# A change to a kernel

A Trainium2 kernel in raw Bass. Each change is traced through the code before it is run; then its result is given, and at the end why.

## The inputs

The reference program's inputs, by name, type and shape:

~~~text
x: float32 [6250, 256]
src: int32 [100000]
dst: int32 [100000]
L0_gnn_W: float32 [256, 256]
L0_gnn_a_l: float32 [1, 4, 64]
L0_gnn_a_r: float32 [1, 4, 64]
L0_ffn_W_gat: float32 [256, 16]
L0_ffn_att_src: float32 [4, 4]
L0_ffn_att_dst: float32 [4, 4]
L0_ffn_b_gat: float32 [16]
L0_ffn_ln_gamma: float32 [16]
L0_ffn_ln_beta: float32 [16]
L0_ffn_W1: float32 [4, 256, 512]
L0_ffn_b1: float32 [4, 512]
L0_ffn_W2: float32 [4, 512, 256]
L0_ffn_b2: float32 [4, 256]
L0_ffn_edge_index: int32 [2, 131072]
~~~

## The kernel

This version passes the check below. Parts that the changes do not touch are left out, as marked.

~~~python
import numpy as np
from contextlib import ExitStack
import concourse.bass as bass
from concourse import mybir
from concourse.alu_op_type import AluOpType as ALU
F32 = mybir.dt.float32
F16 = mybir.dt.float16
BF16 = mybir.dt.bfloat16
I32 = mybir.dt.int32
ACT = mybir.ActivationFunctionType
AX_X = mybir.AxisListType.X
P = 128
LANE_BITS = 7
# ... lines 14 to 19 left out
ROW_BITS = 13
COL_BITS = 13
# ... lines 22 to 26 left out
    def __init__(self, eng, sem, base=0):
        self.eng, self.sem, self.base, self.n = eng, sem, base, 0
    def step(self, ins):
        ins.then_inc(self.sem, 1)
        self.n += 1
        return self.base + self.n
    def wait(self, value=None):
        self.eng.wait_ge(self.sem, self.base + self.n if value is None else value)
    def enter(self, r, per_round):
        self.before, self.per_round = self.base + self.n, per_round
        self.base, self.n = self.before + r * per_round, 0
    def leave(self, rounds):
        assert self.n == self.per_round, (self.n, self.per_round)
        self.base, self.n = self.before + rounds * self.per_round, 0
class Semaphores:
    def __init__(self, nc):
        self.nc, self.held = nc, []
    def new(self, name):
        self.held.append(self.nc.alloc_semaphore(name))
        return self.held[-1]
# ... lines 47 to 51 left out
SLOTS = 1 << (SLOT_BITS - LANE_BITS)
# ... lines 53 to 71 left out
    whole = buf[:, :]
# ... lines 73 to 75 left out
    runs = runs_of([b for b in src_lay if b not in (a, d, held)], src_lay, dst_lay)
    s_at, d_at = (src_lay[held] * value, dst_lay[held] * value) if fixed else (0, 0)
    sa, da = src_lay[a], dst_lay[a]
    turn, up, down, first, second = [], [], [], 0, da
# ... lines 80 to 82 left out
        first, second = da, 0
# ... lines 84 to 89 left out
SHORT, LONG = 9, SLOT_BITS - 9
class Sort:
    def __init__(self, nc, sems, q, ctx, tag, edges, key_dram, val_dram, n_nodes, c, psum):
        def sb(name, s, dt=F32):
            return ctx.enter_context(nc.sbuf_tensor(f"{tag}_{name}", s, dt))
        def sem(name):
            return sems.new(f"{tag}_{name}")
        self.rows = max(p for p in range(1, P + 1) if edges % p == 0 and edges // p <= SLOTS)
        self.cols = edges // self.rows
        assert edges // self.rows <= SLOTS
        self.key_dram, self.val_dram, self.n_nodes, self.c = key_dram, val_dram, n_nodes, c
        self.key, self.val = sb("key", [self.rows, self.cols], I32), sb("val", [self.rows, self.cols], I32)
        self.buf = [sb("code", [P, SLOTS]), sb("spare", [P, SLOTS])]
        self.half = sb("half", [P, SLOTS // 2])
        self.psum = psum
        self.q, self.s_load, self.s_x = q, sem("load"), sem("x")
        self.s_over, self.s_back, self.s_turned, self.s_half = sem("over"), sem("back"), sem("turned"), sem("half")
# ... lines 107 to 111 left out
        key, val = self.key[:, :], self.val[:, :]
        q = self.q
        q.eng = v
# ... lines 115 to 128 left out
    def short_levels(self, v, levels, after=None):
# ... lines 130 to 184 left out
    def turn_over(self, pe, n):
        pe.wait_ge(self.s_over, n + 1)
        for at in range(8):
# ... lines 188 to 209 left out
class RunIndex:
    def __init__(self, nc, ctx, tag, J, n_tiles):
        def sb(name, s, dt=F32):
            return ctx.enter_context(nc.sbuf_tensor(f"{tag}_{name}", s, dt))
        T = n_tiles
        self.J, self.T = J, T
        self.col, self.newrun = sb("col", [P, J], I32), sb("newrun", [P, J], BF16)
# ... lines 217 to 307 stand in the diff
        q = self.q
        q.eng = v
# ... lines 310 to 321 stand in the diff
        q.step(v.tensor_copy(x.last_row[:, :], self.rowf[:, J - 1:J]))
        do(v.tensor_scalar(x.newrun[:, 1:J], self.same[:, 1:J], -BIG, None, ALU.mult))
        q.step(v.tensor_copy(x.row0_idx[:, :], x.first_row[:, :]))
        do(v.tensor_scalar(self.same[:, :], self.rowf, x.first_row[:, 0:1], None, ALU.is_equal))
        do(v.tensor_reduce(self.n_first, self.same[:, :], AX_X, ALU.add))
        do(v.scalar_tensor_tensor(out=self.fix, in0=c["part_id"][:, 0:1], scalar=float(J), in1=self.n_first,
# ... lines 328 to 336 stand in the diff
        q.wait()
class Spread:
    def __init__(self, nc, sems, q, ctx, tag, runs, own, own_table):
        def sb(name, s, dt=F32):
            return ctx.enter_context(nc.sbuf_tensor(f"{tag}_{name}", s, dt))
        def sem(name):
            return sems.new(f"{tag}_{name}")
        J = runs.J
        self.runs, self.own, self.own_table, self.J, self.q = runs, own, own_table, J, q
        self.starts = nc.dram_tensor(f"{tag}_starts", [P * J, HEADS], F32, kind="Internal").ap()
        self.seed, self.row0 = sb("seed", [P, J, HEADS]), sb("row0", [P, HEADS])
        self.s_clear, self.s_zero = sem("clear"), sem("starts_zero")
        self.s_set, self.s_row0, self.s_seed = sem("starts_set"), sem("row0"), sem("seed")
# ... lines 350 to 358 left out
        g.indirect_dma_start(self.starts, bass.IndirectOffsetOnAxis(ap=self.runs.start_idx[:, t:t + 1], axis=0),
                             self.own[:, t, :], None, bounds_check=P * self.J - 1, oob_is_err=False)\
            .then_inc(self.s_set, 16)
    def first_rows(self, g):
        g.wait_ge(self.s_clear, 2)
        g.indirect_dma_start(self.row0[:, :], None, self.own_table,
                             bass.IndirectOffsetOnAxis(ap=self.runs.row0_idx[:, 0:1], axis=0),
                             bounds_check=self.runs.T * P - 1, oob_is_err=False).then_inc(self.s_row0, 16)
    def sync(self, sp):
        sp.wait_ge(self.s_zero, 16)
        sp.wait_ge(self.s_set, 16 * self.runs.T)
# ... lines 370 to 372 left out
        q.eng = v
# ... lines 374 to 380 left out
class Attend:
    RING = 3
    def __init__(self, nc, top, q, ctx, tag, runs, own_edge, carry, table, D, unit, dve_heads, picked):
        def sb(name, s, dt=F32):
            return ctx.enter_context(nc.sbuf_tensor(f"{tag}_{name}", s, dt))
        def sem(name):
            return top.new(f"{tag}_{name}")
        J, U, W = runs.J, unit, D + 2 * HEADS
        assert J % U == 0
        self.runs, self.own_edge, self.table, self.D, self.U, self.W, self.J = runs, own_edge, table, D, U, W, J
# ... lines 391 to 397 left out
        self.s_rows = [sem(f"rows{i}") for i in range(self.RING)]
# ... lines 399 to 401 left out
    def gpsimd(self, g):
        U, TW = self.U, self.D + HEADS
# ... lines 404 to 411 left out
    def sync(self, sp):
        U = self.U
# ... lines 414 to 424 left out
        q.eng = v
# ... lines 426 to 429 left out
        U, D, F, W, runs, q = self.U, self.D, self.F, self.W, self.runs, self.q
        rows, z = self.ring[u % self.RING], u % self.RING
        high, prior = self.high[u % 2], self.high[1 - u % 2]
        new = runs.newrun[:, u * U:(u + 1) * U]
# ... lines 434 to 440 left out
        q.step(v.scalar_tensor_tensor(out=self.score[:, :, :], in0=self.score[:, :, :], scalar=SLOPE,
                                      in1=self.score[:, :, :], op0=ALU.mult, op1=ALU.max))
# ... lines 443 to 458 left out
        n, step = self.dve_heads, max(1, 1024 // (self.dve_heads * F))
# ... lines 460 to 499 left out
        def sb(name, s, dt=F32):
            return ctx.enter_context(nc.sbuf_tensor(f"pick_{name}", s, dt))
        def sem(name):
            return ctx.enter_context(nc.semaphore(f"pick_{name}"))
        self.units, self.U, self.D, self.T = runs.J // unit, unit, D, runs.T
        self.q, self.runs, self.rows, self.att_dram, self.c = q, runs, rows, att_dram, c
        last = self.units - 1
# ... lines 507 to 509 left out
        self.counts = [sum(many for w, _, many in self.stretches if w == u) for u in range(self.units)]
        self.n, self.chunks = sum(self.counts), len(self.chunk)
        self.early = (last - 1) * self.PER_UNIT
        self.G, S = -(-self.T // self.SPAN), self.SPAN
# ... lines 514 to 516 left out
        self.lane, self.att, self.first = kept[:, n:n + self.G], kept[:, n + self.G:n + self.G + D], sb("first", [P, 16], F16)
        hot = self.G * self.COLS * P // 2
        self.hot = [spare[:, z * hot:(z + 1) * hot].bitcast(BF16).rearrange("p (g e) -> p g e", g=self.G) for z in range(2)]
        at = 2 * hot + 2 * S * D
        self.prod = spare[:, 2 * hot:at].rearrange("p (k d s) -> p k d s", k=2, s=S)
        self.code = spare[:, 0:n]
        self.whole, self.node, self.group, self.step = [spare[:, hot + i * n:hot + (i + 1) * n] for i in range(4)]
        self.codes = [codes, spare[:, at:at + P].bitcast(F16)]
        self.ps_node = ctx.enter_context(nc.psum_tensor("pick_node", [P, 512], F32))
        self.ps_rows = [ctx.enter_context(nc.psum_tensor(f"pick_rows{i}", [P, 512], F32)) for i in range(self.BANKS)]
        self.s_att, self.s_code, self.s_turned, self.s_codes = sem("att"), sem("code"), sem("turned"), sem("codes")
        self.s_table, self.s_node, self.s_hot = sem("table"), sem("node"), sem("hot")
# ... lines 529 to 532 left out
        q, n, U, T, D, S, G = self.q, self.n, self.U, self.T, self.D, self.SPAN, self.G
        q.eng = v
        def do(ins):
            q.step(ins)
            q.wait()
        col = self.runs.col[:, :].rearrange("p (u k) -> p u k", k=U)
        whole, node = self.whole.bitcast(I32), self.node.bitcast(I32)
        for to, shift, mask in ((whole, LANE_BITS, (1 << (COL_BITS - LANE_BITS)) - 1), (node, 0, P - 1)):
# ... lines 541 to 556 left out
        q.step(v.scalar_tensor_tensor(out=self.tile[:, :], in0=self.group, scalar=-float(S), in1=self.tile[:, :],
                                      op0=ALU.mult, op1=ALU.add))
        q.step(v.scalar_tensor_tensor(out=self.code, in0=self.group, scalar=float(P), in1=self.code,
                                      op0=ALU.mult, op1=ALU.add))
        for codes in self.codes:
# ... lines 562 to 564 left out
            q.step(v.tensor_scalar(self.lane[:, g:g + 1], self.c["part_id"][:, :], float(g * P), None, ALU.add))
        q.wait()
        v.sem_inc(self.s_code, 1)
        rest = spare[:, 0:G * D * S].rearrange("p (g d s) -> p g d s", g=G, s=S)
# ... lines 569 to 574 left out
        for part in range(3):
# ... lines 576 to 599 left out
        for i, rows in enumerate((self.ROUND, self.n % self.ROUND)):
# ... lines 601 to 609 left out
        G, per = self.G, self.ROUND // self.COLS
# ... lines 611 to 615 left out
        S, G, D = self.SPAN, self.G, self.D
# ... lines 617 to 624 left out
        G, per, first = self.G, self.ROUND // self.COLS, rounds * (self.ROUND // self.COLS)
# ... lines 626 to 634 left out
    def hots(self, v, chunk):
        v.wait_ge(self.s_node, chunk + 1)
        for g in range(self.G):
            v.tensor_scalar(self.hot[chunk % 2][:, g, :], self.ps_node[:, :], self.lane[:, g:g + 1], None, ALU.is_equal)\
                .then_inc(self.s_hot, 1)
    def vector(self, v, att, chunk):
        q, S, D = self.q, self.SPAN, self.D
        q.eng = v
        if chunk + 1 < self.chunks:
            self.hots(v, chunk + 1)
        u, first, many, i = self.chunk[chunk]
        rows = att.ring[u % att.RING]
        if i == 0 and u >= att.RING:
            v.wait_ge(att.s_stored[u % att.RING], 16 * (u // att.RING))
        tiles = self.c["iota16"][:, 0:S].unsqueeze(1).to_broadcast([P, D, S])
# ... lines 650 to 672 left out
    def __init__(self, nc, top, q, ctx, tag, runs, att, acc, c, space, psum=None, stored=()):
        def sb(name, s, dt=F32):
            return ctx.enter_context(nc.sbuf_tensor(f"{tag}_{name}", s, dt))
        def sem(name):
            return top.new(f"{tag}_{name}")
# ... lines 678 to 722 left out
        def do(ins):
            q.step(ins)
            q.wait()
# ... lines 726 to 790 left out
        def sb(name, s, dt=F32):
            return ctx.enter_context(nc.sbuf_tensor(f"{tag}_{name}", s, dt))
        def sem(name):
            return sems.new(f"{tag}_{name}")
# ... lines 795 to 883 left out
    def __init__(self, nc, sems, q, ctx, c, x_dram, w_dram, own_dram, far_dram, own, table, own_table):
        sb, sem = self.tiles(nc, ctx, sems, "np1", q, c, x_dram, w_dram, own_dram, far_dram, own.shape[1])
        def ps(name):
            return ctx.enter_context(nc.psum_tensor(f"np1_{name}", [P, 512], F32))
        self.own, self.table, self.own_table = own, table, own_table
        self.xnT, self.rows = sb("xnT", [P, 2, self.K, P]), sb("rows", [P, 2, BATCH, self.D + HEADS])
        self.psT, self.psH = [ps(f"psT{i}") for i in range(2)], [ps(f"psH{i}") for i in range(2)]
        self.s_tab, self.s_own = [sem("tab0"), sem("tab1")], sem("own_tab")
# ... lines 892 to 945 left out
    def __init__(self, nc, sems, q, ctx, c, col, x_dram, x_mid, w_dram, own_dram, far_dram, xnT, rows, table, own_table):
        sb, sem = self.tiles(nc, ctx, sems, "mid", q, c, x_dram, w_dram, own_dram, far_dram, col.runs.T)
        def ps(name):
            return ctx.enter_context(nc.psum_tensor(f"mid_{name}", [P, 512], F32))
        self.col, self.acc, self.x_mid = col, col.acc, x_mid
        self.xnT, self.rows, self.table, self.own_table = xnT, rows, table, own_table
        self.recip = sb("recip", [P, self.T, HEADS])
        self.psT, self.psH = [ps(f"psT{i}") for i in range(2)], [ps(f"psH{i}") for i in range(2)]
        self.s_added, self.s_mid, self.s_tab = sem("added"), sem("stored"), sem("table")
# ... lines 955 to 1033 left out
class Experts:
# ... lines 1035 to 1041 left out
        def sb(name, s, dt=F32):
            return ctx.enter_context(nc.sbuf_tensor(f"ffn_{name}", s, dt))
        def sem(name):
            return ctx.enter_context(nc.semaphore(f"ffn_{name}"))
# ... lines 1046 to 1127 left out
    def vector(self, v, r, e):
        E, BT = self.E, self.BT
# ... lines 1130 to 1139 left out
class Mix:
    R = 3
    def __init__(self, nc, ctx, gates, ffn, x, space, x_dram, out_dram):
        E, rows, DIM = ffn.products.shape
        self.T, self.E, self.DIM, self.N = rows // P, E, DIM, out_dram.shape[0]
        self.gate, self.products, self.x_dram, self.out_dram, self.x = gates.gate, ffn.products, x_dram, out_dram, x
        def sem(name):
            return ctx.enter_context(nc.semaphore(f"mix_{name}"))
        B, size = BATCH, BATCH * E * DIM
        self.batches, self.per = self.T // B, E * B
        assert self.T % B == 0
        self.ring = [space[:, z * size:(z + 1) * size].rearrange("p (t e d) -> p t e d", t=B, e=E) for z in range(self.R)]
        self.s_in, self.s_v, self.s_out = sem("in"), sem("v"), sem("out")
        self.s_ring = [sem(f"ring{z}") for z in range(self.R)]
# ... lines 1154 to 1192 left out
def divide(q, v, whole, rest, quotient, spare, d):
    def do(ins):
        q.step(ins)
        q.wait()
    do(v.tensor_scalar(rest, whole, 1.0 / d, None, ALU.mult))
    do(v.tensor_copy(spare, rest))
    do(v.tensor_copy(quotient, spare))
    for op, step in ((ALU.is_lt, -1.0), (ALU.is_ge, 1.0)):
        do(v.scalar_tensor_tensor(out=rest, in0=quotient, scalar=-float(d), in1=whole, op0=ALU.mult, op1=ALU.add))
        do(v.tensor_scalar(rest, rest, 0.0 if step < 0 else float(d), step, op, ALU.mult))
        do(v.tensor_tensor(quotient, quotient, rest, ALU.add))
    do(v.scalar_tensor_tensor(out=rest, in0=quotient, scalar=-float(d), in1=whole, op0=ALU.mult, op1=ALU.add))
LIVE = P - 1
SHORT_ROUNDS, TURNING = 1, 4
GROUPS = 3
WIDE = 33
CHAINS = GROUPS * WIDE
UNIT_STEPS = 30
class ChainIndex:
    def __init__(self, nc, ctx, tag, edges, n_tiles, kept):
        def sb(name, s, dt=F32):
            return ctx.enter_context(nc.sbuf_tensor(f"{tag}_{name}", s, dt))
        self.steps = -(-edges // (LIVE * CHAINS))
        self.M, self.T, self.chunks = self.steps * LIVE, n_tiles, self.steps * CHAINS
        self.slots = self.M * CHAINS
        self.rows = P * self.chunks
        M, T = self.M, n_tiles
        self.col, self.end_lane = sb("col", [P, self.chunks], I32), sb("end_lane", [P, self.chunks], F16)
        self.newrun, self.endrun = sb("newrun", [WIDE, GROUPS, M], BF16), sb("endrun", [WIDE, GROUPS, M], BF16)
# ... lines 1222 to 1228 stand in the diff
        assert x.slots <= P * SLOTS and x.chunks % 2 == 0 and x.chunks // 2 <= 512
        self.index, self.q, self.c, self.flat, self.att = index, q, c, flat, att
# ... lines 1231 to 1233 left out
        slot, spare = att.ring[2][:, :, :].rearrange("p u w -> p (u w)"), att.hot[:, :, :, :].rearrange("p b u l -> p (b u l)")
# ... lines 1235 to 1237 left out
        self.code = ends.bitcast(I32).rearrange("p (g m) -> p g m", g=GROUPS)[:, :, 0:M]
        self.end = ends.rearrange("p (g k l) -> p g k l", g=GROUPS, l=P)
# ... lines 1240 to 1246 stand in the diff
        self.row0 = ctx.enter_context(nc.sbuf_tensor(f"{tag}_row0", [WIDE, GROUPS, HEADS], F32))
# ... lines 1248 to 1254 stand in the diff
        self.s_seed, self.s_filled, self.s_units = sem("seed"), sem("filled"), sem("units")
    def load(self, sp):
# ... lines 1257 to 1263 stand in the diff
    def fill(self, sp):
        x = self.index
# ... lines 1266 to 1275 left out
    def places(self, g):
        g.iota(self.place.rearrange("p (k l) -> p k l", k=self.index.steps), [[0, self.index.steps], [1, LIVE]], base=0,
               channel_multiplier=0, allow_small_or_imprecise_dtypes=True).then_inc(self.s_place, 1)
        g.wait_ge(self.s_col, 1)
    def set_starts(self, g):
# ... lines 1281 to 1285 left out
                .then_inc(self.s_set, 16)
        for n in range(GROUPS):
# ... lines 1288 to 1296 stand in the diff
            q.step(ins)
            q.wait()
        def backwards(ap):
            return bass.AP(ap.tensor, ap.offset + M - 1, [list(ap.ap[0]), [-1, M]])
        q.step(v.memset(x.fix_idx[:, :], NOWHERE))
        q.step(v.memset(x.first_row[:, :], -2.0))
# ... lines 1303 to 1327 stand in the diff
        do(v.tensor_copy(rowf, rowf.bitcast(I32)))
        q.step(v.memset(new[:, :, 0:1], 1.0))
# ... lines 1330 to 1354 left out
        whole, rest, quotient, step = [t[0:CHAINS, 0:1] for t in self.div]
        do(v.tensor_reduce(whole, chain, AX_X, ALU.add))
        do(v.tensor_scalar(whole, whole, 1.0, None, ALU.subtract))
        divide(q, v, whole, rest, quotient, self.div_i[0:CHAINS, 0:1], LIVE)
        do(v.scalar_tensor_tensor(out=step, in0=rest, scalar=float(x.chunks), in1=c["part_id"][0:CHAINS, :],
# ... lines 1360 to 1372 stand in the diff
            q.step(v.tensor_copy(x.end_lane[:, i * half:(i + 1) * half], ps[1][:, i, 0:half]))
        q.wait()
# ... lines 1375 to 1388 left out
    def turn_index(self, pe, which, rows):
        x, ident = self.index, self.c["ident"]
        half = x.chunks // 2
        for k in range(x.steps):
            for g in range(GROUPS):
                at = (k * GROUPS + g) * WIDE
                last = pe.transpose(self.att.psS[which][0:rows.shape[3], at // half, at % half:at % half + WIDE], rows[:, g, k, :],
# ... lines 1396 to 1410 stand in the diff
    SUB, NSUB = 11, 3
    def __init__(self, nc, top, q, ctx, tag, index, carry, table, D, c):
        def sb(name, s, dt=F32):
            return ctx.enter_context(nc.sbuf_tensor(f"{tag}_{name}", s, dt))
        def sem(name):
            return top.new(f"{tag}_{name}")
# ... lines 1417 to 1436 left out
        self.s_rows = [sem(f"rows{z}") for z in range(GROUPS)]
        self.s_stored = [sem(f"stored{z}") for z in range(GROUPS)]
        self.s_tail = [sem(f"tail{z}") for z in range(GROUPS)]
        self.s_own = [sem(f"own{z}") for z in range(GROUPS)]
        self.s_idx, self.s_e, self.s_taken, self.s_drop = sem("idx"), sem("e"), sem("taken"), sem("drop")
        self.s_exp, self.s_back, self.s_iota, self.s_msg = sem("exp"), sem("back"), sem("iota"), sem("msg")
        self.s_sum, self.s_out, self.s_carry = sem("sum"), sem("out"), sem("carry_in")
        self.s_pad_pe, self.s_pad_pool = sem("pad_pe"), sem("pad_pool")
    def gather(self, g, n, z):
        g.wait_ge(self.s_stored[z], n(16, 16))
        g.sem_inc(self.s_pad_pool, 1)
        g.tensor_copy(self.idx[:, z, :], self.index.col[:, bass.ds(n(CHAINS, z * WIDE), WIDE)]).then_inc(self.s_idx, 1)
# ... lines 1449 to 1515 left out
    def weigh(self, a, n, z):
        TW, W = self.TW, self.W
# ... lines 1518 to 1604 left out
    def sb(name, s, dt=F32):
        return ctx.enter_context(nc.sbuf_tensor(f"const_{name}", s, dt))
# ... lines 1607 to 1626 left out
class Gates:
    def __init__(self, nc, ctx, acc, self_rows, own, s_acc, bias_dram, gamma_dram, beta_dram, E, parts, space):
        T, W = acc.shape[1], HEADS * E
        def sb(name, s, dt=F32):
            return ctx.enter_context(nc.sbuf_tensor(f"gate_{name}", s, dt))
        def sem(name):
            return ctx.enter_context(nc.semaphore(f"gate_{name}"))
# ... lines 1634 to 1672 left out
    def vector(self, v, part):
# ... lines 1674 to 1680 left out
        def do(ins):
            q.step(ins)
            q.wait()
# ... lines 1684 to 1740 left out
        v.wait_ge(self.s_exp, part + 1)
# ... lines 1742 to 1746 left out
def gnn_moe_kernel(nc, x_dram, src, dst, W, a_l, a_r, W_gat, att_src, att_dst, b_gat, ln_gamma, ln_beta, W1, b1, W2,
# ... lines 1748 to 1752 left out
    E1, E2 = src.shape[0], edge_index.shape[1]
    J2 = SLOTS
    table1 = nc.dram_tensor("table1", [T * P, TW1], F32, kind="Internal").ap()
    table2 = nc.dram_tensor("table2", [T * P, TW2], F32, kind="Internal").ap()
    own_table1 = nc.dram_tensor("own_table1", [T * P, HEADS], F32, kind="Internal").ap()
    own_table2 = nc.dram_tensor("own_table2", [T * P, HEADS], F32, kind="Internal").ap()
    with ExitStack() as ctx:
        def sb(name, s, dt=F32, where=ctx):
            return where.enter_context(nc.sbuf_tensor(name, s, dt))
        c = make_constants(nc, ctx)
        q = Steps(None, ctx.enter_context(nc.semaphore("vector_steps")))
        sems = Semaphores(nc)
        own = sb("own", [P, T, HEADS])
        runs = RunIndex(nc, ctx, "e2", J2, T)
        kept = [sb("e1_end_idx", [P, T], I32), sb("e1_fix_idx", [P, 1], I32), sb("e1_first_row", [P, 1]), sb("e1_last_row", [P, 1])]
        carry1 = sb("at1_carry", [P, TW1 + HEADS])
        early = ctx.enter_context(ExitStack())
# ... lines 1770 to 1780 stand in the diff
            with nc.Block() as block:
                @block.sync
                def _(sp):
                    order.sync(sp)
                    np1.load(sp)
                    sp.wait_ge(s_far, 1)
                    for a in range(4):
                        sp.dma_start(starts1.rearrange("(a p j) h -> a p (j h)", a=4, p=P)[a], order2.buf[0][:, 0:800])\
                            .then_inc(s_low, 16)
                    np1.store(sp)
                    sp.wait_ge(s_low, 64)
                    sp.wait_ge(order.s_over, 1 + LONG)
                    sp.dma_start(flat.rearrange("(p j) -> p j", p=P), order.out[:, :]).then_inc(s_flat, 16)
                    sp.wait_ge(s_flat, 16)
# ... lines 1795 to 1800 stand in the diff
                        g = k - SHORT + np1.batches - 1
                        if g >= 0:
# ... lines 1803 to 1814 left out
                def _(pe):
                    np1.tensor(pe)
# ... lines 1817 to 1827 stand in the diff
                def _(sp):
                    found.load(sp)
# ... lines 1830 to 1843 left out
                def _(pe):
# ... lines 1845 to 1849 left out
                    with pe.Fori(0, TURNING) as r:
# ... lines 1851 to 1856 left out
                        att.turn_scores(pe, n, 1)
                        att.add_runs(pe, n, 1)
# ... lines 1859 to 1877 stand in the diff
                    for z in range(GROUPS):
                        att.weigh(a, n0, z)
                        att.take_sums(a, n0, z)
                    with a.Fori(0, TURNING) as r:
# ... lines 1882 to 1887 left out
                        att.weigh(a, n, 1)
                        att.take_sums(a, n, 1)
# ... lines 1890 to 1895 stand in the diff
                            att.weigh(a, n, z)
                            att.take_sums(a, n, z)
                @block.vector
                def _(v):
# ... lines 1900 to 1904 left out
                    v.wait_ge(found.s_units, 16 * GROUPS)
# ... lines 1906 to 1910 left out
                    for r in range(TURNING):
# ... lines 1912 to 1923 left out
                        att.weigh_rows(v, n, 2)
# ... lines 1925 to 1931 stand in the diff
                        for z in range(GROUPS):
# ... lines 1933 to 1942 stand in the diff
        sems.clear()
        x1 = nc.dram_tensor("x_mid", [T * P, DIM], F32, kind="Internal").ap()
        with ExitStack() as second:
# ... lines 1946 to 1948 left out
            spread = Spread(nc, sems, q, second, "at2", runs, rows2[:, :, TW2:TW2 + HEADS], own_table2)
            with ExitStack() as stage:
                acc1 = sb("acc1", [P, T, TW1 + HEADS], where=stage)
                col = Collect(nc, sems, q, stage, "co1", chains, att, acc1, c, xnT[:, 0, :])
                mid = Middle(nc, sems, q, stage, c, col, x_dram, x1, W_gat, att_dst, att_src, xnT, rows2, table2, own_table2)
                with nc.Block() as block:
# ... lines 1955 to 1960 left out
                    def _(g):
                        col.fix(g)
                        behind = 4
                        for b in range(mid.batches + behind):
# ... lines 1965 to 1967 left out
                            if b >= behind:
                                g.wait_ge(mid.s_rows, b - behind + 1)
# ... lines 1970 to 2094 left out
~~~

## The check

Each version is built for the chip and then run in the instruction-level simulator with its race detector on. The run must end, and the outputs must be finite and agree with the reference within bounds. A version can fail by a data race, a semaphore race, a deadlock, NaN or inf, wrong values, a read of memory that it has not written, or a refusal by the build. The simulator fills memory that was never written with NaN and refuses most reads of bytes that still belong to an earlier tile.

## Change 1, to the kernel above

~~~diff
--- before.py
+++ after.py
@@ -217,91 +217,119 @@
         self.end_idx, self.start_idx = sb("end_idx", [P, T], I32), sb("start_idx", [P, T], I32)
         self.fix_idx, self.row0_idx = sb("fix_idx", [P, 1], I32), sb("row0_idx", [P, 1], I32)
         self.first_row, self.last_row = sb("first_row", [P, 1]), sb("last_row", [P, 1])
-class CountTiles:
+class RankTiles:
     def __init__(self, nc, ctx, n_tiles, psum):
         def sb(name, s, dt=F32):
-            return ctx.enter_context(nc.sbuf_tensor(f"count_{name}", s, dt))
+            return ctx.enter_context(nc.sbuf_tensor(f"rank_{name}", s, dt))
         T = n_tiles
         self.T, self.psum = T, psum
-        self.lane16, self.tile16 = sb("lane16", [P, SLOTS], F16), sb("tile16", [P, SLOTS], F16)
-        self.hot, self.hot_t = sb("hot", [P, 4, P, Counts.GROUP], F16), sb("hot_t", [P, 4, T, Counts.GROUP], F16)
-        self.count, self.none, self.first, self.last = sb("n", [P, T]), sb("none", [P, T]), sb("first", [P, T]), sb("last", [P, T])
-        self.before_t, self.zero_t = sb("before_t", [P, T]), sb("zero_t", [P, T])
-class Counts:
-    GROUP = 8
-    def __init__(self, sems, q, tag, tiles, J, c):
+        self.past, self.parts = sb("past", [P, T, P], BF16), sb("parts", [P, 2, SLOTS], BF16)
+        self.less, self.one = sb("less", [P, SLOTS // 2], BF16), sb("one", [P, 1], BF16)
+        self.node, self.first_row, self.lane = sb("node", [P, T]), sb("first_row", [P, T]), sb("lane", [P, 1])
+        self.row, self.row_i = sb("row", [P, 1]), sb("row_i", [P, 1], I32)
+        self.n, self.many = sb("n", [P, T, 2]), sb("many", [P, T])
+        self.first, self.last = sb("first", [P, T + 1]), sb("last", [P, T])
+        self.count, self.none, self.before_t = sb("count", [P, T]), sb("none", [P, T]), sb("before_t", [P, T])
+        self.shift, self.corner = sb("shift", [P, P]), sb("corner", [P, P])
+    def constants(self, g, ones, s_const):
+        g.affine_select(out=self.shift[:, :], in_=ones, pattern=[[1, P]], compare_op=ALU.is_equal, fill=0.0, base=1,
+                        channel_multiplier=-1).then_inc(s_const, 1)
+        g.memset(self.corner[:, :], 0.0).then_inc(s_const, 1)
+        g.wait_ge(s_const, 2)
+        g.memset(self.corner[0:1, P - 1:P], 1.0).then_inc(s_const, 1)
+class Ranks:
+    def __init__(self, sems, q, tag, tiles, J, edges, c, iota):
         def sem(name):
             return sems.new(f"{tag}_{name}")
-        self.t, self.q, self.J, self.c = tiles, q, J, c
-        self.ps_count, self.ps_pre = tiles.psum[:, 0:tiles.T], tiles.psum[:, 512:512 + 2 * tiles.T]
-        self.s_codes, self.s_hot, self.s_used = sem("codes"), sem("hot"), sem("hot_used")
-        self.s_count, self.s_pre, self.s_cnt_sb = sem("count"), sem("pre"), sem("cnt_sb")
-    def lanes(self, v, code, itmp):
+        self.t, self.q, self.J, self.H, self.edges, self.c, self.iota = tiles, q, J, J // 2, edges, c, iota
+        self.ps = [tiles.psum[:, i * 512:i * 512 + J // 2] for i in range(2)]
+        self.ps_many, self.ps_next = tiles.psum[:, 0:tiles.T], tiles.psum[:, 512:512 + tiles.T]
+        self.s_parts, self.s_rows, self.s_used = sem("rank_parts"), sem("rank_rows"), sem("rank_used")
+        self.s_many, self.s_first, self.s_next = sem("rank_many"), sem("rank_first"), sem("rank_next")
+    def past(self, v, code):
+        q, t, T, c = self.q, self.t, self.t.T, self.c
+        q.eng = v
+        tile = c["iota16"][:, 0:T]
+        q.step(v.memset(t.one[:, :], 1.0))
+        q.step(v.memset(t.first[:, T:T + 1], float(self.edges)))
+        q.step(v.tensor_scalar(t.lane[:, :], c["part_id"][:, :], float(1 << COL_BITS), None, ALU.mult))
+        q.step(v.tensor_scalar(t.row_i[:, :], code[:, 0:1], ((1 << ROW_BITS) - 1) << COL_BITS, None, ALU.bitwise_and))
+        q.wait()
+        q.step(v.tensor_scalar(t.node[:, :], tile, float(1 << (COL_BITS + LANE_BITS)), t.lane[:, 0:1], ALU.mult, ALU.add))
+        q.step(v.tensor_scalar(t.row[:, :], t.row_i[:, :], 1.0 / (1 << COL_BITS), None, ALU.mult))
+        q.wait()
+        q.step(v.tensor_scalar(t.first_row[:, :], tile, -float(P), t.row[:, 0:1], ALU.mult, ALU.add))
+        q.wait()
+        q.step(v.tensor_tensor(t.past[:, :, :], self.iota.unsqueeze(1).to_broadcast([P, T, P]),
+                               t.first_row[:, :].unsqueeze(2).to_broadcast([P, T, P]), ALU.is_gt))
+    def differences(self, v, code, prior, one, two):
         q, t, J = self.q, self.t, self.J
         q.eng = v
-        def do(ins):
-            q.step(ins)
+        bits = ROW_BITS - LANE_BITS
+        for part, mask in enumerate((((1 << bits) - 1) << (COL_BITS + LANE_BITS), (P - 1) << COL_BITS)):
+            q.step(v.tensor_scalar(one, code, mask, None, ALU.bitwise_and))
+            q.step(v.tensor_scalar(two, prior, mask, None, ALU.bitwise_and))
             q.wait()
-        q.step(v.memset(t.zero_t[:, :], 0.0))
-        do(v.tensor_scalar(itmp, code, COL_BITS, P - 1, ALU.logical_shift_right, ALU.bitwise_and))
-        do(v.tensor_copy(t.lane16[:, 0:J], itmp))
-        do(v.tensor_scalar(itmp, code, COL_BITS + LANE_BITS, (1 << (ROW_BITS - LANE_BITS)) - 1,
-                           ALU.logical_shift_right, ALU.bitwise_and))
-        do(v.tensor_copy(t.tile16[:, 0:J], itmp))
-        v.sem_inc(self.s_codes, 1)
-    def hots(self, v, r, per_round, i):
-        G, t, c = self.GROUP, self.t, self.c
-        v.wait_ge(self.s_used, r * per_round + (i + 1))
-        at = bass.ds(r * (per_round * G) + i * G, G)
-        v.tensor_tensor(t.hot[:, i % 4, :, :], t.lane16[:, at].unsqueeze(1).to_broadcast([P, P, G]),
-                        c["each16"][:, :, :], ALU.is_equal)
-        v.tensor_tensor(t.hot_t[:, i % 4, :, :], t.tile16[:, at].unsqueeze(1).to_broadcast([P, t.T, G]),
-                        c["each16"][:, 0:t.T, :], ALU.is_equal).then_inc(self.s_hot, 1)
+            q.step(v.tensor_tensor(t.parts[:, part, 0:J], one, two, ALU.subtract))
+            q.wait()
+        v.sem_inc(self.s_parts, 1)
+    def begin_rows(self, pe):
+        pe.sem_inc(self.s_used, 2)
+        pe.wait_ge(self.s_parts, 1)
+    def rows(self, pe, at, first, i):
+        t, H = self.t, self.H
+        past = t.past[:, bass.ds(at + i, 1), :].rearrange("p o q -> p (o q)")
+        for half in range(2):
+            pe.wait_ge(self.s_used, first * 2 + (2 * i + half + 1))
+            pe.matmul(self.ps[half], past, t.parts[:, 0, half * H:(half + 1) * H], start=True, stop=False)
+            pe.matmul(self.ps[half], past, t.parts[:, 1, half * H:(half + 1) * H], start=False, stop=True)\
+                .then_inc(self.s_rows, 1)
+    def below(self, v, at, first, i):
+        t, H = self.t, self.H
+        for half in range(2):
+            v.wait_ge(self.s_rows, first * 2 + (2 * i + half + 1))
+            v.tensor_scalar(t.less[:, 0:H], self.ps[half], t.node[:, bass.ds(at + i, 1)], 0.0, ALU.is_lt, ALU.add,
+                            accum_out=t.n[:, bass.ds(at + i, 1), half]).then_inc(self.s_used, 1)
+    def end_rows(self, pe):
+        t, T = self.t, self.t.T
+        pe.wait_ge(self.s_used, 2 * T + 2)
+        for i in range(T):
+            last = pe.matmul(self.ps_many[:, i:i + 1], t.past[:, i, :], t.one[:, :], start=True, stop=True)
+        last.then_inc(self.s_many, 1)
+        pe.wait_ge(self.s_first, 1)
+        pe.matmul(self.ps_next, t.shift[:, :], t.first[:, 0:T], start=True, stop=False)
+        pe.matmul(self.ps_next, t.corner[:, :], t.first[:, 1:T + 1], start=False, stop=True).then_inc(self.s_next, 1)
     def positions(self, v, start_idx):
         t, T, q = self.t, self.t.T, self.q
         q.eng = v
         def do(ins):
             q.step(ins)
             q.wait()
-        v.wait_ge(self.s_count, 1)
-        do(v.tensor_copy(t.count[:, :], self.ps_count))
-        v.sem_inc(self.s_cnt_sb, 1)
-        v.wait_ge(self.s_pre, 1)
-        do(v.tensor_tensor_scan(t.before_t[:, :], t.zero_t[:, :], self.ps_pre[:, T:2 * T], 0.0, ALU.add, ALU.add))
-        do(v.tensor_tensor(t.before_t[:, :], t.before_t[:, :], self.ps_pre[:, T:2 * T], ALU.subtract))
-        do(v.tensor_tensor(t.first[:, :], t.before_t[:, :], self.ps_pre[:, 0:T], ALU.add))
+        v.wait_ge(self.s_used, 2 * T + 2)
+        do(v.tensor_tensor(t.many[:, :], t.n[:, :, 0], t.n[:, :, 1], ALU.add))
+        v.wait_ge(self.s_many, 1)
+        do(v.tensor_scalar(t.before_t[:, :], self.ps_many, 1.0, float(self.J), ALU.subtract, ALU.mult))
+        do(v.tensor_tensor(t.many[:, :], t.many[:, :], t.before_t[:, :], ALU.add))
+        do(v.tensor_scalar(t.first[:, 0:T], t.many[:, :], 0.0, None, ALU.max))
+        v.sem_inc(self.s_first, 1)
+        v.wait_ge(self.s_next, 1)
+        do(v.tensor_tensor(t.count[:, :], self.ps_next, t.first[:, 0:T], ALU.subtract))
         do(v.tensor_scalar(t.none[:, :], t.count[:, :], 0.0, float(NOWHERE), ALU.is_equal, ALU.mult))
-        do(v.tensor_tensor(t.before_t[:, :], t.first[:, :], t.none[:, :], ALU.add))
+        q.step(v.tensor_scalar(t.last[:, :], self.ps_next, 1.0, 0.0, ALU.subtract, ALU.max))
+        do(v.tensor_tensor(t.before_t[:, :], t.first[:, 0:T], t.none[:, :], ALU.add))
         do(v.tensor_copy(start_idx, t.before_t[:, :]))
-    def last_positions(self, v):
-        t, q = self.t, self.q
-        q.step(v.tensor_tensor(t.last[:, :], t.first[:, :], t.count[:, :], ALU.add))
-        q.wait()
-        q.step(v.tensor_scalar(t.last[:, :], t.last[:, :], 1.0, 0.0, ALU.subtract, ALU.max))
-        q.wait()
-    def begin_counts(self, pe):
-        pe.sem_inc(self.s_used, 4)
-        pe.wait_ge(self.s_codes, 1)
-        pe.matmul(self.ps_count, self.c["ones"][:, :], self.t.zero_t[:, :], start=True, stop=False)
-    def counts(self, pe, r, per_round, i):
-        pe.wait_ge(self.s_hot, r * per_round + (i + 1))
-        for k in range(self.GROUP):
-            last = pe.matmul(self.ps_count, self.t.hot[:, i % 4, :, k], self.t.hot_t[:, i % 4, :, k], start=False, stop=False)
-        last.then_inc(self.s_used, 1)
-    def end_counts(self, pe):
-        t, T, c = self.t, self.t.T, self.c
-        pe.matmul(self.ps_count, c["ones"][:, :], t.zero_t[:, :], start=False, stop=True).then_inc(self.s_count, 1)
-        pe.wait_ge(self.s_cnt_sb, 1)
-        pe.matmul(self.ps_pre[:, 0:T], c["before"][:, :], t.count[:, :], start=True, stop=True)
-        pe.matmul(self.ps_pre[:, T:2 * T], c["ones"][:, :], t.count[:, :], start=True, stop=True)\
-            .then_inc(self.s_pre, 1)
 class Runs:
-    def __init__(self, sems, q, tag, index, order, tiles, c):
+    def __init__(self, sems, q, tag, index, order, tiles, c, iota):
         assert index.J == SLOTS and order.rows == P and order.cols == SLOTS
         self.index, self.J, self.q, self.c, self.code = index, index.J, q, c, order.out
         self.itmp, self.rowf, self.same = order.key, order.val[:, :].bitcast(F32), order.buf[1]
         self.fix, self.n_first = tiles.before_t[:, 0:1], tiles.before_t[:, 1:2]
-        self.counts = Counts(sems, q, tag, tiles, index.J, c)
+        self.prior, self.s_prior = order.val[:, :], sems.new(f"{tag}_prior")
+        self.s_sorted, self.sorted = order.s_over, 1 + LONG
+        self.ranks = Ranks(sems, q, tag, tiles, index.J, order.rows * order.cols, c, iota)
+    def load_prior(self, a):
+        a.wait_ge(self.s_sorted, self.sorted)
+        a.dma_start(self.prior[1:P, :].bitcast(F32), self.code[0:P - 1, :]).then_inc(self.s_prior, 16)
     def read(self, v):
         J, c, x = self.J, self.c, self.index
         code = self.code[:, :].bitcast(I32)
@@ -310,12 +338,15 @@
         def do(ins):
             q.step(ins)
             q.wait()
-        self.counts.lanes(v, code, self.itmp[:, :])
+        q.step(v.memset(self.prior[0:1, :], 0))
+        self.ranks.past(v, code)
+        q.step(v.tensor_scalar(x.col[:, :], code, (1 << COL_BITS) - 1, None, ALU.bitwise_and))
+        v.wait_ge(self.s_prior, 16)
+        q.wait()
+        self.ranks.differences(v, code, self.prior, self.itmp[:, :], self.same[:, :].bitcast(I32))
         do(v.tensor_scalar(self.itmp[:, :], code, COL_BITS, (1 << ROW_BITS) - 1,
                            ALU.logical_shift_right, ALU.bitwise_and))
-        q.step(v.tensor_copy(self.rowf, self.itmp[:, :]))
-        q.step(v.tensor_scalar(x.col[:, :], code, (1 << COL_BITS) - 1, None, ALU.bitwise_and))
-        q.wait()
+        do(v.tensor_copy(self.rowf, self.itmp[:, :]))
         do(v.tensor_tensor(self.same[:, 1:J], self.rowf[:, 1:J], self.rowf[:, 0:J - 1], ALU.not_equal))
         q.step(v.memset(x.newrun[:, 0:1], -BIG))
         q.step(v.tensor_copy(x.first_row[:, :], self.rowf[:, 0:1]))
@@ -328,9 +359,8 @@
                                   op0=ALU.mult, op1=ALU.add))
         do(v.tensor_scalar(x.fix_idx[:, :], self.fix, 1.0, None, ALU.subtract))
     def positions(self, v):
-        x, t, q = self.index, self.counts.t, self.q
-        self.counts.positions(v, x.start_idx[:, :])
-        self.counts.last_positions(v)
+        x, t, q = self.index, self.ranks.t, self.q
+        self.ranks.positions(v, x.start_idx[:, :])
         q.step(v.tensor_tensor(t.last[:, :], t.last[:, :], t.none[:, :], ALU.add))
         q.wait()
         q.step(v.tensor_copy(x.end_idx[:, :], t.last[:, :]))
@@ -1222,7 +1252,7 @@
         self.start_idx, self.row0_idx = sb("start_idx", [P, T], I32), sb("row0_idx", [WIDE, GROUPS], I32)
         self.end_idx, self.fix_idx, self.first_row, self.last_row = kept
 class ChainRuns:
-    def __init__(self, nc, sems, q, ctx, tag, index, flat, tiles, att, own, own_table, starts, c):
+    def __init__(self, nc, sems, q, ctx, tag, index, edges, flat, tiles, att, own, own_table, starts, c):
         def sem(name):
             return sems.new(f"{tag}_{name}")
         x, M, K = index, index.M, index.steps
@@ -1240,7 +1270,7 @@
         at += GROUPS * K * P
         self.place, self.by_chain = slot[0:WIDE, at:at + M], slot[0:CHAINS, at + M:at + 2 * M]
         self.tmp = slot[0:WIDE, at + 2 * M:at + 2 * M + GROUPS * K].rearrange("p (g k) -> p g k", g=GROUPS)
-        self.even, self.itmp = spare[:, 0:self.J].bitcast(I32), spare[:, self.J:2 * self.J].bitcast(I32)
+        self.even, self.prior, self.itmp, self.itmp2 = [spare[:, i * self.J:(i + 1) * self.J].bitcast(I32) for i in range(4)]
         self.rowf = spare[0:WIDE, 0:GROUPS * M].rearrange("p (g m) -> p g m", g=GROUPS)
         homes = [slot[0:WIDE, 0:M * HEADS], slot[0:WIDE, M * HEADS:2 * M * HEADS], spare[0:WIDE, 0:M * HEADS]]
         self.seeds = [home.rearrange("p (m h) -> p m h", h=HEADS) for home in homes]
@@ -1248,7 +1278,7 @@
         self.div = [ctx.enter_context(nc.sbuf_tensor(f"{tag}_div{i}", [P, x.T], F32)) for i in range(4)]
         self.div_i = ctx.enter_context(nc.sbuf_tensor(f"{tag}_div_i", [P, x.T], I32))
         self.units = nc.dram_tensor(f"{tag}_own_units", [K, GROUPS, WIDE, LIVE * HEADS], F32, kind="Internal").ap()
-        self.counts = Counts(sems, q, tag, tiles, self.J, c)
+        self.ranks = Ranks(sems, q, tag, tiles, self.J, edges, c, att.iota)
         self.s_code, self.s_even, self.s_chain, self.s_place = sem("code_in"), sem("even_in"), sem("by_chain_in"), sem("place")
         self.s_colf, self.s_turn, self.s_col, self.s_starts = sem("colf"), sem("index_turned"), sem("col"), sem("starts_found")
         self.s_ends, self.s_index, self.s_set, self.s_row0 = sem("ends"), sem("index"), sem("starts_set"), sem("row0")
@@ -1257,7 +1287,9 @@
         x = self.index
         sp.dma_start(self.code, self.flat[0:x.slots].bitcast(I32).rearrange("(g i m) -> i g m", g=GROUPS, i=WIDE))\
             .then_inc(self.s_code, 16)
-        sp.dma_start(self.even, self.flat[0:P * self.J].bitcast(I32).rearrange("(p j) -> p j", p=P)).then_inc(self.s_even, 16)
+        codes = self.flat[0:P * self.J].bitcast(I32).rearrange("(p j) -> p j", p=P)
+        sp.dma_start(self.even, codes).then_inc(self.s_even, 16)
+        sp.dma_start(self.prior[1:P, :], codes[0:P - 1, :]).then_inc(self.s_even, 16)
         sp.dma_start(self.by_chain, self.flat[0:x.slots].rearrange("(p m) -> p m", p=CHAINS)).then_inc(self.s_chain, 16)
     def by_group(self, g):
         return self.starts[g * WIDE * self.index.M:(g + 1) * WIDE * self.index.M, :].rearrange("(i m) h -> i m h", i=WIDE)
@@ -1288,9 +1320,8 @@
             g.indirect_dma_start(self.row0[:, n, :], None, self.own_table,
                                  bass.IndirectOffsetOnAxis(ap=x.row0_idx[:, n:n + 1], axis=0),
                                  bounds_check=x.T * P - 1, oob_is_err=False).then_inc(self.s_row0, 16)
-    COUNT_ROUNDS = 5
     def vector(self, v):
-        x, q, c, counts = self.index, self.q, self.c, self.counts
+        x, q, c, ranks = self.index, self.q, self.c, self.ranks
         M, K = x.M, x.steps
         q.eng = v
         def do(ins):
@@ -1303,25 +1334,26 @@
         q.step(v.memset(x.last_row[:, :], -1.0))
         q.step(v.memset(x.col[96:P, :], 0))
         q.step(v.memset(self.row0[:, :, :], 0.0))
+        q.step(v.memset(self.prior[0:1, :], 0))
         v.wait_ge(self.s_code, 16)
         do(v.tensor_scalar(self.colf.bitcast(I32), self.code, (1 << COL_BITS) - 1, None, ALU.bitwise_and))
         do(v.tensor_copy(self.colf, self.colf.bitcast(I32)))
         v.sem_inc(self.s_colf, 1)
         do(v.tensor_scalar(x.row0_idx[:, :], self.code[:, :, 0], COL_BITS, (1 << ROW_BITS) - 1,
                            ALU.logical_shift_right, ALU.bitwise_and))
-        v.wait_ge(self.s_even, 16)
-        counts.lanes(v, self.even, self.itmp)
+        v.wait_ge(self.s_even, 32)
+        v.wait_ge(self.att.s_iota, 1)
+        ranks.past(v, self.even)
         v.wait_ge(self.s_turn, 1)
         half, ps = x.chunks // 2, self.att.psS
         for i in range(2):
             q.step(v.tensor_copy(x.col[0:LIVE, i * half:(i + 1) * half], ps[0][0:LIVE, i, 0:half]))
         q.wait()
         v.sem_inc(self.s_col, 1)
-        per_round = self.J // counts.GROUP // self.COUNT_ROUNDS
-        with v.Fori(0, self.COUNT_ROUNDS) as r:
-            for i in range(per_round):
-                counts.hots(v, r, per_round, i)
-        counts.positions(v, x.start_idx[:, :])
+        ranks.differences(v, self.even, self.prior, self.itmp, self.itmp2)
+        for t in range(x.T):
+            ranks.below(v, 0, 0, t)
+        ranks.positions(v, x.start_idx[:, :])
         v.sem_inc(self.s_starts, 1)
         rowf, new = self.rowf, self.colf
         do(v.tensor_scalar(rowf.bitcast(I32), self.code, COL_BITS, (1 << ROW_BITS) - 1, ALU.logical_shift_right, ALU.bitwise_and))
@@ -1360,13 +1392,12 @@
                                   op0=ALU.mult, op1=ALU.add))
         do(v.scalar_tensor_tensor(out=step, in0=quotient, scalar=float(CHAINS), in1=step, op0=ALU.mult, op1=ALU.add))
         do(v.tensor_copy(x.fix_idx[0:CHAINS, :], step))
-        counts.last_positions(v)
         whole, quotient, step, lane = [t[:, :] for t in self.div]
-        divide(q, v, counts.t.last[:, :], whole, quotient, self.div_i[:, :], M)
+        divide(q, v, ranks.t.last[:, :], whole, quotient, self.div_i[:, :], M)
         divide(q, v, whole, lane, step, self.div_i[:, :], LIVE)
         do(v.scalar_tensor_tensor(out=step, in0=step, scalar=float(CHAINS), in1=quotient, op0=ALU.mult, op1=ALU.add))
         do(v.scalar_tensor_tensor(out=step, in0=lane, scalar=float(x.chunks), in1=step, op0=ALU.mult, op1=ALU.add))
-        do(v.tensor_tensor(step, step, counts.t.none[:, :], ALU.add))
+        do(v.tensor_tensor(step, step, ranks.t.none[:, :], ALU.add))
         q.step(v.tensor_copy(x.end_idx[:, :], step))
         v.wait_ge(self.s_turn, 2)
         for i in range(2):
@@ -1396,15 +1427,13 @@
                                     ident[0:WIDE, 0:WIDE])
         last.then_inc(self.s_turn, 1)
     def tensor(self, pe):
-        counts = self.counts
+        ranks = self.ranks
         pe.wait_ge(self.s_colf, 1)
         self.turn_index(pe, 0, self.colf.rearrange("p g (k l) -> p g k l", k=self.index.steps))
-        counts.begin_counts(pe)
-        per_round = self.J // counts.GROUP // self.COUNT_ROUNDS
-        with pe.Fori(0, self.COUNT_ROUNDS) as r:
-            for i in range(per_round):
-                counts.counts(pe, r, per_round, i)
-        counts.end_counts(pe)
+        ranks.begin_rows(pe)
+        for t in range(self.index.T):
+            ranks.rows(pe, 0, 0, t)
+        ranks.end_rows(pe)
         pe.wait_ge(self.s_ends, 1)
         self.turn_index(pe, 1, self.end)
 class ChainAttend:
@@ -1770,11 +1799,10 @@
         turned = early.enter_context(nc.psum_tensor("turned", [P, SLOTS], F32))
         chains = ChainIndex(nc, early, "e1", E1, T, kept)
         order2 = Sort(nc, sems, q, early, "e2", E2, edge_index[1], edge_index[0], N, c, turned)
-        tiles = CountTiles(nc, early, T, turned)
-        found2 = Runs(sems, q, "e2", runs, order2, tiles, c)
+        tiles = RankTiles(nc, early, T, turned)
         flat = nc.dram_tensor("e1_flat", [P * SLOTS], F32, kind="Internal").ap()
         starts1 = nc.dram_tensor("e1_starts", [P * 800, HEADS], F32, kind="Internal").ap()
-        s_flat, s_far, s_low = sems.new("flat"), sems.new("far_low"), sems.new("starts_low")
+        s_flat, s_far, s_low, s_const = sems.new("flat"), sems.new("far_low"), sems.new("starts_low"), sems.new("matrices")
         with ExitStack() as stage:
             order = Sort(nc, sems, q, stage, "e1", E1, src, dst, N, c, turned)
             np1 = First(nc, sems, q, stage, c, x_dram, W, a_l, a_r, own, table1, own_table1)
@@ -1795,6 +1823,7 @@
                 @block.gpsimd
                 def _(g):
                     g.memset(order2.buf[0][:, :], -BIG).then_inc(s_far, 1)
+                    tiles.constants(g, c["ones"][:, :], s_const)
                 @block.vector
                 def _(v):
                     def after(k):
@@ -1817,11 +1846,12 @@
                     order.tensor(pe)
         with ExitStack() as stage:
             att = ChainAttend(nc, sems, q, stage, "at1", chains, carry1, table1, D1, c)
-            found = ChainRuns(nc, sems, q, stage, "e1", chains, flat, tiles, att, own, own_table1, starts1, c)
+            found2 = Runs(sems, q, "e2", runs, order2, tiles, c, att.iota)
+            found = ChainRuns(nc, sems, q, stage, "e1", chains, E1, flat, tiles, att, own, own_table1, starts1, c)
             rest = chains.steps - SHORT_ROUNDS - TURNING
-            ahead, per_round = 8, 40
-            shares = [range(0, 7), range(7, 14), range(14, 20), range(20, 27), range(27, 33), range(33, per_round)]
-            assert 2 * TURNING == LONG and (ahead + per_round * rest) * Counts.GROUP == J2
+            ahead, per_round = 1, 16
+            shares = [range(0, 3), range(3, 6), range(6, 9), range(9, 11), range(11, 14), range(14, per_round)]
+            assert 2 * TURNING == LONG and ahead + per_round * rest == T
             n0 = counter(0, 0)
             with nc.Block() as block:
                 @block.sync
@@ -1859,19 +1889,19 @@
                         order2.turn_back(pe, r * 2 + 1)
                         att.turn_scores(pe, n, 2)
                         att.add_runs(pe, n, 2)
-                    found2.counts.begin_counts(pe)
+                    found2.ranks.begin_rows(pe)
                     for i in range(ahead):
-                        found2.counts.counts(pe, 0, 0, i)
+                        found2.ranks.rows(pe, 0, 0, i)
                     with pe.Fori(0, rest) as r:
                         n = counter(r, SHORT_ROUNDS + TURNING)
                         for z in range(GROUPS):
                             att.turn_scores(pe, n, z)
                             for i in shares[2 * z]:
-                                found2.counts.counts(pe, r, per_round, ahead + i)
+                                found2.ranks.rows(pe, r * per_round + ahead, r * per_round + ahead, i)
                             att.add_runs(pe, n, z)
                             for i in shares[2 * z + 1]:
-                                found2.counts.counts(pe, r, per_round, ahead + i)
-                    found2.counts.end_counts(pe)
+                                found2.ranks.rows(pe, r * per_round + ahead, r * per_round + ahead, i)
+                    found2.ranks.end_rows(pe)
                 @block.scalar
                 def _(a):
                     att.begin_scalar(a)
@@ -1890,6 +1920,7 @@
                         order2.copy_back(a, r * 2 + 1)
                         att.weigh(a, n, 2)
                         att.take_sums(a, n, 2)
+                    found2.load_prior(a)
                     with a.Fori(0, rest) as r:
                         n = counter(r, SHORT_ROUNDS + TURNING)
                         for z in range(GROUPS):
@@ -1925,7 +1956,7 @@
                         order2.low_stages(v, k + 1)
                     found2.read(v)
                     for i in range(ahead):
-                        found2.counts.hots(v, 0, 0, i)
+                        found2.ranks.below(v, 0, 0, i)
                     with v.Fori(0, rest) as r:
                         n = counter(r, SHORT_ROUNDS + TURNING)
                         q.enter(r, GROUPS * UNIT_STEPS)
@@ -1933,10 +1964,10 @@
                             att.one_hots(v, n, z)
                             att.scores(v, n, z)
                             for i in shares[2 * z]:
-                                found2.counts.hots(v, r, per_round, ahead + i)
+                                found2.ranks.below(v, r * per_round + ahead, r * per_round + ahead, i)
                             att.weigh_rows(v, n, z)
                             for i in shares[2 * z + 1]:
-                                found2.counts.hots(v, r, per_round, ahead + i)
+                                found2.ranks.below(v, r * per_round + ahead, r * per_round + ahead, i)
                         q.leave(rest)
                     found2.positions(v)
         early.close()
~~~

### Trace

1. Hunks in order.
- `CountTiles`/`Counts` become `RankTiles`/`Ranks`. New SBUF tiles are `past`, `parts`, `less`, `one`, `node`, `n`, `shift`, `corner` and small ones. New semaphores are `rank_parts`, `rank_rows`, `rank_used`, `rank_many`, `rank_first`, `rank_next`.
- `Runs` gains `prior` (in `order.val`), `s_prior` and `load_prior` on the scalar queue.
- `Runs.read` calls `past` and `differences`; `Runs.positions` drops `last_positions`.
- `ChainRuns` takes `edges`, cuts `spare` into four J-wide pieces, and loads `prior` on `s_even`.
- `ChainRuns.vector` and `tensor` unroll T tiles in place of a `Fori`.
- The main body builds `found2` later, adds `tiles.constants` on gpsimd, sets `ahead, per_round = 1, 16` with new `shares`, and calls `rows`/`below`.

2. Constants. `2 * TURNING == LONG` gives LONG 8, SLOT_BITS 17, SLOTS 1024. The old assertion (8 + 40·rest)·8 = 1024 gives rest 3. The new one needs T = 1 + 16·3 = 49, which fits the old 4·T-wide tiles but is not printed as a number. The shares 0-3, 3-6, 6-9, 9-11, 11-14, 14-16 cover 16 without a gap.

3. Is the arithmetic right? `past[p,t,q]` is 1 where `iota[q] > row[p] - 128 t`, so where partition p's first row lies below node 128t+q. The codes are sorted, so this is a prefix of k partitions. `parts` holds the row field of partition p minus that of p-1, and row 0 of `prior` is 0. The matmul telescopes to the row of partition k-1 in every column. `below` counts columns under `node`, giving n, and `first = max(0, n + (k-1)·J)`.
 - For k = 0, node 0: sum 0, 0 < 0 is false, n = 0, first = max(0, -J) = 0.
 - For k = 0, node > 0: n = J, first = 0.
 - Both are right.

4. Is bf16 exact? The high part is a 6-bit difference times 2^20, the low part a 7-bit difference times 2^13. Both fit bf16's 8 significant bits. PSUM sums are multiples of 2^13 below 2^26, exact in fp32. `node` is t·2^20 + p·2^13 on the same scale. Padding codes past the edges were excluded by the old count only if their tile field was at least 49; such rows exceed every node here also, so first stays at the start of the padding.

5. `shift` selects 1 - p + q == 0, so p = q+1 and `ps_next[q,t] = first[q+1,t]`. `corner[0,127] = 1` adds `first[0,t+1]` in row 127. `first[:, T]` is set to `edges`. So `count = next - first` and `last = next - 1`, equal to the old values.

6. Who orders `constants`? The two first writes reach `s_const` 2, then `g.wait_ge(s_const, 2)`, then the single corner element. The third increment is never waited on; the readers are in the next `nc.Block()`. Nothing printed contradicts the block boundary ordering them, but how the boundary does so is not printed.

7. Handshake by hand. `begin_rows` adds 2 to `s_used`. Row pass 0 waits 1, pass 1 waits 2, both met. Pass 2 (i=1, half 0) waits 3, met by `below` 0, which has read bank 0. Pass k waits k+1, so `below` 0..k-2 have finished. `below` k waits `s_rows` k+1. In the loop at r=1, at = 17: i=0 waits 34+1 for half 0, the next after tile 16's second pass (2·16+2 = 34). Last: r=2, i=15, tile 48, half 1: 66+32 = 98; the final `s_used` is 100 = 2T+2. The counts close with `pe.wait_ge(self.s_used, 2 * T + 2)`.

8. Banks: `psum[:, 0:H]` and `psum[:, 512:512+H]`, H at most 512, are separate 2 KiB banks. Each pass opens with `start=True` and closes with `stop=True`. `ps_many` reuses bank 0 and `ps_next` bank 1 only after all of `below`. No two engines meet in a bank.

9. Can the tighter handshake deadlock? Old `hots` could run four groups ahead; `below` needs its own `rows`. PE issues turn_scores, even share, add_runs, odd share. Vector issues one_hots, scores, even share, weigh_rows, odd share. The even share follows turn_scores on PE and precedes weigh_rows on vector; the odd share follows add_runs. A cycle would need turn_scores to wait for this unit's weigh_rows, against the flow the names show. Those bodies are left out.

10. Chain order. Vector waits `s_turn` 1, raises `s_col`, runs `differences`, raises `s_parts`. PE raises `s_turn` in `turn_index` before `begin_rows`. `end_rows` waits `s_first`, raised in `positions` after `s_many`. No circle there. `s_even` rises by 16 twice and is waited at 32, the full sum, so both loads have landed. The new wait on `att.s_iota` asks the scalar engine to write the iota independently; the line that raises it is left out.

11. Second sort. `load_prior` waits `s_over` at `1 + LONG`, the same value the first sort's store uses. It writes `order.val` rows 1 to 127; vector memsets row 0. `rowf`, the same bytes, is written only after `differences` ends with `q.wait()`.

12. `differences` writes `same = order.buf[1]` while `code = order.out` is still needed, and the scalar DMA also reads it. Previously `same` was written after the last use of `code`. If `out` were `buf[1]`, values would break. The line that sets `out` is left out, so this stays open.

13. `less` is written by successive `below` calls with no wait on the previous one. It is never read. VectorE is strict FIFO and the Trainium skill's vector page says the next op waits for the pipe to empty, though it warns this is no fence for a read of the result; here there is only write after write. `n` has its own column per call and is read after `s_used` 100. A detector stricter than queue order would object.

14. Reuse between the two Ranks: `past`, `parts`, `one`, `first` are last read by PE before `s_next`, which vector waits for before starting `found2`. `last` and `none` are used by the chain's divides before `found2.positions` on the same queue, under `q.wait()`.

15. Legality. `below` takes one PSUM input, an fp32 pointer scalar and an immediate, with bf16 output to SBUF and fp32 accumulator. PSUM is not written by vector. Register offsets come through `bass.ds`, as before. `q.leave` still balances, since `below` steps no `q`.

16. Space. Old about 16,600 bytes per partition. New: past 12,544, parts 4,096, less 1,024, matrices 1,024, rest near 1,800, so about 20,500. Growth is near 4 KiB and the total cannot be formed. Four J pieces of `spare` lie in `att.hot`; `rowf` already needs 3·1016 = 3048 words there, and four pieces of 800 (if J is 800, from the starts table) need 3200. A seed of 1016·HEADS words also lies there, larger for any HEADS of 4.

17. Weighing: no printed line fails. The riskiest new access is the PSUM double use by `rows` and `below`, closed by `pe.wait_ge(self.s_used, first * 2 + (2 * i + half + 1))`. Open remainders are `less`, `order.out` and space. The forecast is that the version passes.

Verdict before the run: it passes the check (chance of passing: 69 in 100).

### Result

The version failed with a data race.

~~~text
RaceCondition: Single-core race (core 0)
WRITE(rank_less) without proper synchronization with prior op WRITE(rank_less) which is DVE instruction #467, but this WRITE is only synchronized with DVE instructions through #466.
Prior Instruction I-5138 : DVE TensorScalarPtr wait:S[e1_rank_rows]>=1 out=[dt.bfloat16@rank_less_set:[[512, 128], [1, 400]], dt.float32@rank_n_set:[[98, 128], [2, 1]]] in=[dt.float32@turned_set:[[1024, 128], [1, 400]], dt.float32@rank_node_set:[[49, 128], [1, 1]], 0] op0=AluOpType.is_lt reverse0=False op1=AluOpType.add reverse1=False apply_transpose=False is_tensor_scalar_addr=False is_scalar_tensor_tensor=False is_tensor_tensor_scan=False negate_second_output=False  update:S[e1_rank_used]++1
Current Instruction I-5140 : DVE TensorScalarPtr wait:S[e1_rank_rows]>=2 out=[dt.bfloat16@rank_less_set:[[512, 128], [1, 400]], dt.float32@rank_n_set+1:[[98, 128], [2, 1]]] in=[dt.float32@turned_set+512:[[1024, 128], [1, 400]], dt.float32@rank_node_set:[[49, 128], [1, 1]], 0] op0=AluOpType.is_lt reverse0=False op1=AluOpType.add reverse1=False apply_transpose=False is_tensor_scalar_addr=False is_scalar_tensor_tensor=False is_tensor_tensor_scan=False negate_second_output=False  update:S[e1_rank_used]++1
~~~

## Trying a fix

Step 13 found it. #467 (I-5138) is `below` 0, writing `rank_less`; I-5140, `below` 1, rewrites it after waiting only for `e1_rank_rows` 2, so it is ordered through #466. Each `below` needs the previous one's `s_used` increment; waiting costs no SBUF.

~~~diff
--- before.py
+++ after.py
@@ -288,4 +288,5 @@
         t, H = self.t, self.H
         for half in range(2):
+            v.wait_ge(self.s_used, first * 2 + (2 * i + half + 2))
             v.wait_ge(self.s_rows, first * 2 + (2 * i + half + 1))
             v.tensor_scalar(t.less[:, 0:H], self.ps[half], t.node[:, bass.ds(at + i, 1)], 0.0, ALU.is_lt, ALU.add,
~~~

Pass k now waits for `s_used` k+2: the 2 from `begin_rows` plus all k earlier passes. Later increments follow the wait on the same engine, and PE needs only k+1, so no circle arises. Both sorts and the `Fori` shares use this line. No space is added. Remaining risks are a second fault the early stop hid, chiefly `order.out` against `order.buf[1]`, and the extra register waits. A pass is likely. Chance of passing: 78 in 100.

The patched version passed the check.

The run confirms that the added wait closes the reported pair and that no second fault follows in the check; the patched version was not run on a chip. It cures the fault with a real order: each `below` starts after the previous one has completed. That gives up any overlap between neighbouring passes on VectorE and keeps the rest of the change. "Needs" holds while both halves share one `less` row, and an explicit drain of VectorE would serve too.

## Why change 1 failed

The deciding rule comes from the message: two writes of VectorE to the same bytes need an order by completion, and queue order alone does not count. Before the change, `hots` had four slots for four credits, so reusing a slot waited for PE, which had waited for the earlier write.

What objects here is the check: no printed line reads `less`, so no printed result rests on the order of these writes, and the Trainium skill's PSUM page calls the VectorE queue strict FIFO. On a chip: not run.

The trace in hindsight. Step 13 set its own finding aside because the bytes are never read and the queue is FIFO. Step 17 kept `less` as an open remainder, yet the forecast was a pass and the PSUM double use was ranked as the riskiest new access. Its "no printed line fails" is false: the `v.tensor_scalar` in `below` is printed, and it is the line that failed. Step 13 also cited the pipe emptying without that page's qualification that an op which is not held starts earlier.

Step 7 already held the numbers: passes 0 and 1 are "both met" by the initial 2, so nothing but queue order separates `below` 0 from `below` 1. The removed code showed the pattern: four credits, `pe.sem_inc(self.s_used, 4)`, with four slots, `t.hot[:, i % 4, :, :]`. The new code has two credits and two PSUM banks, but only one `less` row.

Step 16's small items sum to 1,978 bytes, not near 1,800, so the new total is about 20,670; its growth of near 4 KiB holds. The message confirms J = 800 and T = 49. The doubts left open in steps 12 and 16 did not fail in the patched version.

To carry over. When a rewrite changes a credit handshake, count the credits against the slots of every buffer the engine writes under it, including a throwaway `out` beside `accum_out`; this detector wants an order by completion, direct or through another engine, even between two writes of VectorE to the same bytes.
